# A change to a kernel

A Trainium2 kernel in raw Bass. Each change is traced through the code before it is run; then its result is given, and at the end why.

## The inputs

From the reference program:

~~~python
kernel_name = 'mk_decoder_preln_d2_seqx_r4_0b3fae'
~~~

The reference program's inputs, by name, type and shape:

~~~text
x: float32 [4, 512, 256]
ctx_768: float32 [4, 1601, 192]
mask_BxS2_bk0: bool [4, 1601]
L0_attn_in_proj_weight: float32 [768, 256]
L0_attn_in_proj_bias: float32 [768]
L0_attn_out_proj_weight: float32 [256, 256]
L0_attn_out_proj_bias: float32 [256]
L0_xattn_W_q: float32 [256, 512]
L0_xattn_W_k: float32 [192, 512]
L0_xattn_W_v: float32 [192, 512]
L0_xattn_W_o: float32 [512, 256]
L0_xattn_b_o: float32 [256]
L0_ffn_Wr: float32 [8, 256]
L0_ffn_A: float32 [8, 64, 256]
L0_ffn_Bw: float32 [8, 256, 64]
L1_attn_in_proj_weight: float32 [768, 256]
L1_attn_in_proj_bias: float32 [768]
L1_attn_gamma: float32 [1, 1, 768]
L1_attn_linear_alpha: float32 [1, 1, 256]
L1_attn_linear_gamma: float32 [1, 1, 256]
L1_attn_out_proj_weight: float32 [256, 256]
L1_attn_out_proj_bias: float32 [256]
L1_xattn_Wq: float32 [256, 1024]
L1_xattn_Wk: float32 [192, 1024]
L1_xattn_Wv: float32 [192, 1024]
L1_xattn_Wo: float32 [1024, 256]
L1_xattn_bo: float32 [256]
L1_ffn_w_gate: float32 [8, 256]
L1_ffn_w_in: float32 [8, 1024, 256]
L1_ffn_w_out: float32 [8, 256, 1024]
~~~

## The kernel

This version passes the check below. Parts that the changes do not touch are left out, as marked.

~~~python
from contextlib import ExitStack, contextmanager
import concourse.bass as bass
from concourse import mybir
F32 = mybir.dt.float32
F32R = mybir.dt.float32r
U8 = mybir.dt.uint8
ALU = mybir.AluOpType
ACT = mybir.ActivationFunctionType
AX = mybir.AxisListType
P = 128
B, S, C = 4, 512, 256
NT = S // P
CK = C // P
H, D = 16, 16
S2, CC = 1601, 192
S2E = S2 + S2 % 2
KT = -(-S2 // P)
TAIL = S2 - (KT - 1) * P
DH = 64
# ... lines 20 to 23 left out
CHUNKS = [(0, 400), (400, 400), (800, 400), (1200, S2E - 1200)]
NC = len(CHUNKS)
VG = [(0, 4), (4, 4), (8, 4), (12, KT - 12)]
def rows_of(kt):
    return P if kt < KT - 1 else TAIL
def raw(ap):
    return ap.bitcast(F32)
class Core:
    def __init__(self, nc, ctx, a, out):
        self.nc, self.a, self.out, self.stages = nc, a, out, 0
        self.x_out = ctx.enter_context(nc.semaphore("x_out"))
        def sb(name, shape, dt=F32):
            return ctx.enter_context(nc.sbuf_tensor(name, shape, dt))
# ... lines 37 to 39 left out
        self.ident = sb("ident", [P, P])
        self.stats = sb("stats", [P, NT, 6])
        self.mv = sb("mv", [P, NT, 2])
        self.std = sb("std", [P, NT])
        self.rstd = sb("rstd", [P, NT])
        self.KA = sb("KA", [P, 2, 2, S2E], F32R)
# ... lines 46 to 62 stand in the diff
        self.rec = sb("rec", [P, 2, NT])
        self.small = sb("small", [P, 512])
        self.tri = sb("tri", [P, E1, E1])
        self.ones = sb("ones", [P, P])
        self.HTs = self.OT
        self.bank = [ctx.enter_context(nc.psum_tensor(f"bank{i}", [P, 512], F32)) for i in range(8)]
    @contextmanager
    def stage(self):
        nc, names = self.nc, []
        self.stages += 1
        def sem(name):
            names.append(nc.alloc_semaphore(f"{name}_{self.stages}"))
            return names[-1]
# ... lines 76 to 79 left out
    def load_inputs(self):
        nc, a = self.nc, self.a
        with self.stage() as (sem, ctx):
            x_in, zeroed, made = sem("x_in"), sem("zeroed"), sem("made")
            block = ctx.enter_context(nc.Block())
            @block.sync
            def _(sp):
                sp.dma_start(self.X[:, :, :], a["x"].rearrange("b (t p) c -> p (b t) c", p=P)).then_inc(x_in, 16)
                sp.wait_ge(x_in, 16)
            @block.gpsimd
            def _(pool):
# ... lines 91 to 97 left out
                pool.affine_select(out=self.tri[:, :, :], in_=self.tri[:, :, :], compare_op=ALU.is_gt, fill=0.0,
                                   base=0, pattern=[[1, E1], [-1, E1]], channel_multiplier=0).then_inc(made, 1)
                pool.memset(self.C0[:, S2:S2E], 0.0).then_inc(made, 1)
                pool.memset(self.C1[:, S2:S2E], 0.0).then_inc(made, 1)
    def cross_constants(self):
        nc = self.nc
        with self.stage() as (sem, ctx):
            made = sem("ones_made")
            block = ctx.enter_context(nc.Block())
# ... lines 107 to 115 stand in the diff
                            dve.tensor_copy(self.KB[DH:DH + 1, par, a, o:o + w], self.small[DH:DH + 1, 0:w]).then_inc(made, 1)
    def store_outputs(self):
        nc = self.nc
        with ExitStack() as ctx:
# ... lines 120 to 122 left out
            def _(sp):
                sp.dma_start(self.out.rearrange("b (t p) c -> p (b t) c", p=P), self.X[:, :, :]).then_inc(x_out, 16)
                sp.wait_ge(x_out, 16)
    def norm(self, b):
        nc = self.nc
        X, Hn, HT = self.X, self.Hn, self.HT
        with self.stage() as (sem, ctx):
# ... lines 130 to 150 left out
            def _(act):
                act.wait_ge(var_ready, 1)
                act.activation(self.rstd[:, :], self.std[:, :], ACT.Sqrt).then_inc(std_ready, 1)
                act.wait_ge(turned, 1)
                act.activation(HT[:, 0, :], self.bank[0][:, :], ACT.Copy).then_inc(std_ready, 1)
            @block.tensor
            def _(pe):
                pe.wait_ge(rows_ready, NT)
                for k in range(CK):
                    for t in range(NT):
                        last = pe.transpose(self.bank[k][:, t * P:(t + 1) * P], Hn[:, t, k * P:(k + 1) * P], self.ident[:, :])
                    last.then_inc(turned, 1)
    def stacked(self, h, keys):
        if h < 8:
            t = self.KB if keys else self.KA
            flat = t[:, :, :, :].rearrange("p a h n -> p (a h n)")
            return flat[0:3 * D + 1, h * S:(h + 1) * S]
        if keys:
            return self.SK1[0:3 * D + 1, (h - 8) * S:(h - 7) * S]
        t = self.QA if h < 12 else self.QB
        return t[:, :, :, :].rearrange("p a h n -> p (a h n)")[0:3 * D + 1, (h % 4) * S:(h % 4 + 1) * S]
    def self_project(self, b):
        nc, a, HT, bank = self.nc, self.a, self.HT, self.bank
        w = self.W[:, 0:CK * 3 * C].rearrange("p (k n) -> p k n", k=CK)
        full = self.W[:, 2048:3072].rearrange("p (r n) -> p r n", r=2)
        bcol = self.W[:, 3072:3076]
# ... lines 177 to 207 stand in the diff
            def _(pe):
                pe.wait_ge(w_in, 16)
                for i in range(4):
                    if i >= 2:
                        pe.wait_ge(full_ready, i - 1)
                    for k in range(CK):
                        last = pe.matmul(bank[i % 2][:, :], w[:, k, i * P:(i + 1) * P], HT[:, k, :],
                                         start=(k == 0), stop=(k == CK - 1))
                    last.then_inc(q_ready, 1)
                for t in range(NT):
                    for k in range(CK):
                        last = pe.matmul(bank[2 + t][:, 0:C], HT[:, k, t * P:(t + 1) * P], w[:, k, 2 * C:3 * C],
# ... lines 220 to 222 left out
            def _(act):
                for i in range(4):
                    act.wait_ge(full_ready, i + 1)
                    act.activation(HI[:, i, :], full[:, i % 2, :], ACT.Copy).then_inc(hi_ready, 1)
            @block.vector
            def _(dve):
# ... lines 229 to 240 left out
                for t in range(NT):
                    dve.wait_ge(q_ready, 5 + t)
                    dve.tensor_tensor(self.SV[:, t, :, 0:D], bank[2 + t][:, 0:C].rearrange("p (h d) -> p h d", h=H),
                                      vbias.rearrange("p (h d) -> p h d", h=H), ALU.add).then_inc(v_done, 1)
    def self_attend(self, b):
        nc, bank = self.nc, self.bank
        SPAN = S + (NT - 1) * P
        relq = self.W[:, 0:SPAN]
        relk = self.W[:, SPAN:2 * SPAN]
        stripq = self.W[:, 2 * SPAN:4 * SPAN].rearrange("p (r x) -> p r x", r=2)
# ... lines 251 to 256 stand in the diff
        with self.stage() as (sem, ctx):
            rel, sq_ready, sk_ready, sc_ready, biased, probs, used, mx_ready, mx_done, row_ready, row_done, o_step, o_done = (
# ... lines 259 to 265 stand in the diff
                          allow_small_or_imprecise_dtypes=True).then_inc(rel, 1)
                pool.iota(relk, [[1, SPAN]], base=-(NT - 1) * P, channel_multiplier=-1,
                          allow_small_or_imprecise_dtypes=True).then_inc(rel, 1)
            @block.tensor
# ... lines 270 to 275 stand in the diff
                              self.stacked(h, True)[0:2 * D, :], start=True, stop=True).then_inc(mx_ready, 1)
                def max_row(h):
# ... lines 278 to 280 left out
                    for t in range(NT):
                        last = pe.matmul(RB[0:1, t * P:(t + 1) * P], m4[:, h % 2, t:t + 1], ident[:, :],
# ... lines 283 to 343 left out
            def _(dve):
# ... lines 345 to 353 left out
                def normalise(h):
                    o = OB[h % 2][:, 0:NT * (D + 1)].rearrange("p (t d) -> p t d", t=NT)
                    dve.wait_ge(used, NT * (h + 1))
                    dve.reciprocal(rec[:, h % 2, :], o[:, :, D]).then_inc(o_step, 1)
                    dve.wait_ge(o_step, h + 1)
                    dve.tensor_tensor(A[:, :, h * D:(h + 1) * D], o[:, :, 0:D],
                                      rec[:, h % 2, :].unsqueeze(2).to_broadcast([P, NT, D]), ALU.mult).then_inc(o_done, 1)
                for m in range(AHEAD):
                    maxima(m)
                for n in range(N):
# ... lines 364 to 369 left out
                    if n + AHEAD < N:
                        maxima(n + AHEAD)
                    if n >= 6 and n % NT == 2:
                        normalise((n - 6) // NT)
                normalise(H - 1)
    def project_out(self, b, w_dram, bias_dram, gamma_dram=None):
# ... lines 376 to 382 stand in the diff
            block = ctx.enter_context(nc.Block())
            @block.sync
            def _(sp):
                sp.dma_start(w, w_dram.rearrange("(k p) n -> p k n", p=P)).then_inc(w_in, 16)
                sp.dma_start(bias, bias_dram.partition_broadcast(P)).then_inc(b_in, 16)
                if gamma_dram is not None:
                    sp.dma_start(gamma, gamma_dram.partition_broadcast(P)).then_inc(b_in, 16)
            @block.tensor
            def _(pe):
                for k in range(CK):
                    for t in range(NT):
                        last = pe.transpose(bank[k][:, t * P:(t + 1) * P], A[:, t, k * P:(k + 1) * P], self.ident[:, :])
# ... lines 395 to 397 left out
                for t in range(NT):
                    for k in range(CK):
                        last = pe.matmul(bank[2 + t][:, 0:C], HT[:, k, t * P:(t + 1) * P], w[:, k, :],
# ... lines 401 to 403 left out
            def _(act):
                for k in range(CK):
                    act.wait_ge(turned, k + 1)
                    act.activation(HT[:, k, :], bank[k][:, :], ACT.Copy).then_inc(copied, 1)
            @block.vector
            def _(dve):
                dve.wait_ge(b_in, 16 if gamma_dram is None else 32)
                n = 0
                for t in range(NT):
# ... lines 413 to 417 left out
                    if gamma_dram is not None:
                        dve.tensor_tensor(out[:, t % 2, :], out[:, t % 2, :], gamma, ALU.mult).then_inc(step, 1)
                        n += 1
                        dve.wait_ge(step, n)
                    dve.tensor_tensor(x, out[:, t % 2, :], x, ALU.add).then_inc(step, 1)
                    n += 1
# ... lines 424 to 431 stand in the diff
        wk = W[:, 2 * inner:4 * inner].rearrange("p (k n) -> p k n", k=2)
        wv = W[:, 4 * inner:6 * inner].rearrange("p (k n) -> p k n", k=2)
        wo = W[:, 6 * inner:8 * inner].rearrange("p (j n) -> p j n", j=pairs)
        qscale = self.small[:, 0:1]
        keybias = self.small[:, 16:16 + KT]
# ... lines 437 to 469 stand in the diff
            k_high, q_high, k_twice, q_twice = sem("x_khigh"), sem("x_qhigh"), sem("x_ktwice"), sem("x_qtwice")
            block = ctx.enter_context(nc.Block())
            def wait_job(eng, job):
                i = place[job]
                eng.wait_ge(job_done[i % 2], i // 2 + 1)
            @block.sync
            def _(sp):
# ... lines 477 to 488 left out
                for p in range(pairs):
                    par = p % 2
# ... lines 491 to 493 left out
                    sp.dma_start(raw(QB[0:DH, par, 0, :]), raw(QA[0:DH, par, 0, :])).then_inc(q_twice, 16)
                    sp.dma_start(raw(QB[0:DH, par, 1, :]), raw(QA[DH:P, par, 1, :])).then_inc(q_twice, 16)
                    sp.wait_ge(k_high, NC * (p + 1))
                    sp.dma_start(raw(KA[DH:P, par, 0, :]), raw(KA[0:DH, par, 0, :])).then_inc(k_twice, 16)
                    sp.dma_start(raw(KA[0:DH, par, 1, :]), raw(KA[DH:P, par, 1, :])).then_inc(k_twice, 16)
            @block.gpsimd
            def _(pool):
                pool.wait_ge(bo_in, 16)
# ... lines 502 to 507 stand in the diff
                    kind, p, c = x
                    i = place[x]
                    J = JB[i % 2]
                    if i >= 2:
                        pe.wait_ge(job_done[i % 2], i // 2)
                    if kind == "k":
                        o, w = CHUNKS[c]
                        pe.matmul(J[:, 0:w], wk[:, 0, p * P:(p + 1) * P], C0[:, o:o + w], start=True, stop=False)
                        last = pe.matmul(J[:, 0:w], wk[0:CC - P, 1, p * P:(p + 1) * P], C1[:, o:o + w], start=False, stop=True)
                    elif kind == "q":
                        for k in range(CK):
                            last = pe.matmul(J[:, :], wq[:, k, p * P:(p + 1) * P], HT[:, k, :], start=(k == 0), stop=(k == CK - 1))
                    elif kind == "v":
                        t0, n = VG[c]
                        for t in range(t0, t0 + n):
                            r, o = rows_of(t), (t - t0) * P
                            pe.matmul(J[0:r, o:o + P], C0[:, t * P:t * P + r], wv[:, 0, p * P:(p + 1) * P], start=True, stop=False)
                            last = pe.matmul(J[0:r, o:o + P], C1[:, t * P:t * P + r], wv[0:CC - P, 1, p * P:(p + 1) * P],
                                             start=False, stop=True)
                    elif kind == "row":
# ... lines 528 to 539 stand in the diff
                    last.then_inc(job_ready[i % 2], 1)
                def maxima(j, i):
                    par, h, t, (o, w) = j // 2 % 2, j % 2, i // NC, CHUNKS[i % NC]
                    rows = slice(0, DH) if h == 0 else slice(DH, P)
                    m = NT * NC * j + i
                    if m >= 2:
                        pe.wait_ge(mx_done, m - 1)
                    pe.matmul(MB[m % 2][:, 0:w], QA[rows, par, h, t * P:(t + 1) * P], KA[rows, par, h, o:o + w],
                              start=True, stop=True).then_inc(mx_ready, 1)
                def maxima_inputs(j):
                    p = j // 2
                    wait_job(pe, ("q", p, 0))
                    wait_job(pe, ("k", p, NC - 2))
                    wait_job(pe, ("k", p, NC - 1))
                pe.wait_ge(w_in, 16 * 6)
                pe.wait_ge(c_in, 32)
# ... lines 556 to 596 stand in the diff
            @block.scalar
            def _(act):
                def job(x):
# ... lines 600 to 606 stand in the diff
                        o, w = CHUNKS[c]
                        if c == 0 and p >= 2:
                            act.wait_ge(sc_ready, 2 * KT * (p - 1))
                        act.activation(KA[0:DH, par, 0, o:o + w], J[0:DH, 0:w], ACT.Copy)
                        act.activation(KA[DH:P, par, 1, o:o + w], J[DH:P, 0:w], ACT.Copy).then_inc(k_high, 1)
                    elif kind == "q":
                        act.activation(QA[0:DH, par, 0, :], J[0:DH, :], ACT.Copy, scale=qscale[0:DH])
                        act.activation(QA[DH:P, par, 1, :], J[DH:P, :], ACT.Copy, scale=qscale[DH:P]).then_inc(q_high, 1)
# ... lines 615 to 647 stand in the diff
            def _(dve):
                steps = [0]
                def link(ins):
                    steps[0] += 1
                    ins.then_inc(o_step, 1)
                    dve.wait_ge(o_step, steps[0])
                def job(x):
                    kind, p, c = x
                    i, par = place[x], p % 2
                    J = JB[i % 2]
                    if kind == "k":
                        o, w = CHUNKS[c]
                        dve.wait_ge(k_high, NC * p + c + 1)
                        dve.tensor_tensor(KB[0:DH, par, 0, o:o + w], J[0:DH, 0:w], KA[0:DH, par, 0, o:o + w], ALU.subtract)
                        dve.tensor_tensor(KB[0:DH, par, 1, o:o + w], J[DH:P, 0:w], KA[DH:P, par, 1, o:o + w],
                                          ALU.subtract).then_inc(job_done[i % 2], 1)
                    elif kind == "q":
                        dve.wait_ge(q_high, p + 1)
                        dve.scalar_tensor_tensor(QA[DH:P, par, 0, :], J[0:DH, :], qscale[0:DH], QA[0:DH, par, 0, :],
# ... lines 667 to 672 stand in the diff
                        x2 = X[:, b * NT + 2 * c:b * NT + 2 * c + 2, :]
                        dve.tensor_tensor(x2, J[:, :].rearrange("p (t n) -> p t n", t=2), x2, ALU.add)\
                           .then_inc(job_done[i % 2], 1)
                def maxima(j, i):
                    o, w = CHUNKS[i % NC]
# ... lines 678 to 681 left out
                    if masked:
                        dve.tensor_tensor_reduce(MB[m % 2][:, 0:w], MB[m % 2][:, 0:w], maskadd[:, o:o + w], 1.0, -BIG,
                                                 ALU.add, ALU.max, out).then_inc(mx_done, 1)
                    else:
                        dve.tensor_reduce(out, MB[m % 2][:, 0:w], AX.X, ALU.max).then_inc(mx_done, 1)
                def maxima_end(j):
                    dve.wait_ge(mx_done, NT * NC * (j + 1))
# ... lines 689 to 703 stand in the diff
                    link(dve.tensor_copy(maskadd, mask_rows))
                    link(dve.tensor_reduce(allowed, maskadd, AX.X, ALU.max))
                    link(dve.tensor_copy(keybias, mask_cols))
                    link(dve.tensor_scalar(maskadd, maskadd, -1.0, BIG, ALU.add, ALU.mult))
                    link(dve.tensor_scalar(maskadd, maskadd, allowed, None, ALU.mult))
                    link(dve.tensor_scalar(keybias, keybias, -1.0, BIG, ALU.add, ALU.mult))
                    link(dve.tensor_scalar(keybias, keybias, allowed, None, ALU.mult))
                    dve.tensor_scalar(qscale, allowed, DH ** -0.5, None, ALU.mult).then_inc(prep, 1)
                else:
                    dve.memset(qscale, DH ** -0.5).then_inc(prep, 1)
# ... lines 714 to 733 stand in the diff
        rows, G = logits.shape[0], logits.shape[1]
        scratch = self.HTs[0:rows]
        n = G * E1 * E1
        more = scratch[:, 0:n].rearrange("p (g e j) -> p g e j", g=G, e=E1)
        same = scratch[:, n:2 * n].rearrange("p (g e j) -> p g e j", g=G, e=E1)
# ... lines 739 to 741 left out
        other = logits.unsqueeze(2).to_broadcast(full)
# ... lines 743 to 756 left out
    def mixture0(self, b):
        nc, a, HT, Hn, X, bank, W = self.nc, self.a, self.HT, self.Hn, self.X, self.bank, self.W
# ... lines 759 to 762 left out
        WB = W[:, 2560:2560 + CK * C].rearrange("p (k n) -> p k n", k=CK)
# ... lines 764 to 767 left out
        with self.stage() as (sem, ctx):
# ... lines 769 to 773 left out
            def _(sp):
                sp.dma_start(wr, a["wr0T"].rearrange("(k p) e -> p k e", p=P)).then_inc(w_in, 16)
                sp.dma_start(wa, a["A0"].rearrange("(k p) n -> p k n", p=P)).then_inc(w_in, 16)
                sp.dma_start(wb, a["B0T"].rearrange("(k p) n -> p k n", p=P)).then_inc(w_in, 16)
            @block.gpsimd
            def _(pool):
                for t in range(NT):
                    x = X[:, b * NT + t, :]
                    pool.tensor_tensor(x, x, Hn[:, t, :], ALU.add).then_inc(based, 1)
# ... lines 783 to 803 left out
            def _(act):
                act.wait_ge(to_exp, 1)
                act.activation(exps[:, 1], exps[:, 0], ACT.Exp).then_inc(from_exp, 1)
                act.wait_ge(wb_ready, 1)
                act.activation(WB, bank[2][:, :].rearrange("p (k n) -> p k n", k=CK), ACT.Copy).then_inc(wb_done, 1)
            @block.vector
            def _(dve):
                steps = [0]
                def link(ins):
                    steps[0] += 1
                    ins.then_inc(step, 1)
                    dve.wait_ge(step, steps[0])
# ... lines 816 to 829 left out
                for t in range(NT):
                    x = X[:, b * NT + t, :]
                    dve.wait_ge(y_ready, t + 1)
                    dve.tensor_tensor(x, bank[3 + t][:, 0:C], x, ALU.add).then_inc(step, 1)
    def attention1(self, b):
        nc, a, HT, bank, W = self.nc, self.a, self.HT, self.bank, self.W
        w = W[:, 0:CK * 3 * C].rearrange("p (k n) -> p k n", k=CK)
        bias = W[:, 1536:1536 + 3 * C]
        gamma = W[:, 2304:2304 + 3 * C]
        alpha = self.bias[:, 0:C]
# ... lines 840 to 846 stand in the diff
        sc = self.small[:, 0:R * B].rearrange("p (r s) -> p r s", s=B)[:, :, 0:b + 1]
        pr = self.small[:, R * B:2 * R * B - R].rearrange("p (r s) -> p r s", s=B - 1)
        m = self.bias[:, 512:512 + R]
        full = [P, R, b + 1]
        with self.stage() as (sem, ctx):
            w_in, b_in, y_ready, step, to_exp, from_exp = (
                sem("t_w"), sem("t_b"), sem("t_y"), sem("t_step"), sem("t_toexp"), sem("t_fromexp"))
            block = ctx.enter_context(nc.Block())
            @block.sync
            def _(sp):
                sp.dma_start(w, a["w1_in"].rearrange("(k p) n -> p k n", p=P)).then_inc(w_in, 16)
                sp.dma_start(bias, a["b1_in"].partition_broadcast(P)).then_inc(b_in, 16)
                sp.dma_start(gamma, a["gamma1"].partition_broadcast(P)).then_inc(b_in, 16)
                sp.dma_start(alpha, a["alpha1"].partition_broadcast(P)).then_inc(b_in, 16)
            @block.tensor
            def _(pe):
                pe.wait_ge(w_in, 16)
                for t in range(NT):
                    for o, n, J in ((0, 2 * C, bank[2 * t]), (2 * C, C, bank[2 * t + 1])):
                        for k in range(CK):
                            last = pe.matmul(J[:, 0:n], HT[:, k, t * P:(t + 1) * P], w[:, k, o:o + n],
                                             start=(k == 0), stop=(k == CK - 1))
                    last.then_inc(y_ready, 1)
            @block.scalar
            def _(act):
                act.wait_ge(to_exp, 1)
                act.activation(sc, sc, ACT.Exp, scale=D ** -0.5).then_inc(from_exp, 1)
            @block.vector
            def _(dve):
# ... lines 876 to 879 left out
                def link(ins):
                    done(ins)
                    dve.wait_ge(step, steps[0])
# ... lines 883 to 904 left out
                for s in range(b + 1):
                    dst = A if s == 0 else prod[s % 2]
                    link(dve.tensor_tensor(dst.rearrange("p (r d) -> p r d", d=D), Vb[s].rearrange("p (r d) -> p r d", d=D),
                                           sc[:, :, s].unsqueeze(2).to_broadcast([P, R, D]), ALU.mult))
                    if s > 0:
                        link(dve.tensor_tensor(A, A, dst, ALU.add))
                done(dve.tensor_tensor(self.Hn[:, :, :], self.Hn[:, :, :], alpha.unsqueeze(1).to_broadcast([P, NT, C]), ALU.mult))
    def expert_products(self):
        nc, a, bank, W = self.nc, self.a, self.bank, self.W
# ... lines 914 to 920 stand in the diff
        with self.stage() as (sem, ctx):
            in0, in1, ready, taken = sem("w_in0"), sem("w_in1"), sem("w_ready"), sem("w_taken")
            block = ctx.enter_context(nc.Block())
            @block.sync
            def _(sp):
                for e in range(E1):
                    if e >= 2:
                        sp.wait_ge(ready, e - 1)
                    sp.dma_start(first[e % 2], a["w_in1"][e].rearrange("(k p) n -> p k n", p=P)).then_inc((in0, in1)[e % 2], 16)
                    sp.dma_start(second[e % 2], a["w_out1T"][e].rearrange("(k p) n -> p k n", p=P)).then_inc((in0, in1)[e % 2], 16)
            @block.tensor
            def _(pe):
                for e in range(E1):
# ... lines 934 to 936 left out
                    for m in range(CK):
                        for k in range(KF):
                            last = pe.matmul(bank[e % 2][:, m * C:(m + 1) * C], first[e % 2][:, k, m * P:(m + 1) * P],
# ... lines 940 to 942 left out
            def _(act):
                for e in range(E1):
                    act.wait_ge(ready, e + 1)
                    act.activation(WE[:, :, e, :], bank[e % 2][:, :].rearrange("p (k n) -> p k n", k=CK), ACT.Copy).then_inc(taken, 1)
    def mixture1(self, b):
        nc, a, HT, X, bank, W = self.nc, self.a, self.HT, self.X, self.bank, self.W
        WE = W[:, 0:CK * E1 * C].rearrange("p (k n) -> p k n", k=CK)
# ... lines 950 to 952 left out
        YB = bank[2:6]
# ... lines 954 to 958 left out
            def _(sp):
                sp.dma_start(wg, a["wg1T"].rearrange("(k p) e -> p k e", p=P)).then_inc(w_in, 16)
# ... lines 961 to 977 left out
            def _(act):
                act.wait_ge(to_exp, 1)
                act.activation(eout, ein, ACT.Exp).then_inc(from_exp, 1)
# ... lines 981 to 983 left out
                def link(ins):
                    steps[0] += 1
                    ins.then_inc(step, 1)
                    dve.wait_ge(step, steps[0])
# ... lines 988 to 1005 left out
    def run(self):
# ... lines 1007 to 1016 left out
            self.mixture0(b)
        for b in range(B):
# ... lines 1019 to 1025 stand in the diff
        self.expert_products()
        for b in range(B):
            self.norm(b)
# ... lines 1029 to 1068 left out
~~~

## The check

Each version is built for the chip and then run in the instruction-level simulator with its race detector on. The run must end, and the outputs must be finite and agree with the reference within bounds. A version can fail by a data race, a semaphore race, a deadlock, NaN or inf, wrong values, a read of memory that it has not written, or a refusal by the build. The simulator fills memory that was never written with NaN and refuses most reads of bytes that still belong to an earlier tile.

## Change 1, to the kernel above

~~~diff
--- before.py
+++ after.py
@@ -46,17 +46,19 @@
         self.KB = sb("KB", [DH + 1, 2, 2, S2E], F32R)
         self.QA = sb("QA", [P, 2, 2, S], F32R)
         self.QB = sb("QB", [DH + 1, 2, 2, S], F32R)
-        self.V = sb("V", [P, 2, KT, 2, DH + 1])
-        self.PR = sb("PR", [P, 4, S])
-        self.On = sb("On", [P, 2, NT, P])
+        self.V = sb("V", [P, 2, KT, 2, DH])
+        self.SV = self.V[:, :, :, :, :].rearrange("p a k h d -> p (a k h d)")[:, 0:NT * H * (D + 1)].rearrange(
+            "p (t h d) -> p t h d", t=NT, h=H)
+        self.PR = sb("PR", [P, 6, S])
+        self.ACC = sb("ACC", [P, 2, 2, S])
+        self.On = self.ACC[:, :, 0, :].rearrange("p a (t n) -> p a t n", t=NT)
         self.OT = sb("OT", [P, 1024])
         self.C0 = sb("C0", [P, S2E])
         self.C1 = sb("C1", [CC - P, S2E])
         self.W = sb("W", [P, 8192])
-        self.HI = sb("HI", [P, 4, S], F32R)
+        self.HI = self.KA[:, :, :, :].rearrange("p a h n -> p (a h n)")[:, 8 * S:12 * S].rearrange("p (i n) -> p i n", i=4)
         self.LO = sb("LO", [P, 4, S], F32R)
         self.SK1 = sb("SK1", [P, 8 * S], F32R)
-        self.SV = sb("SV", [P, NT, H, D + 1])
         self.bias = sb("bias", [P, 3 * C])
         self.mx = sb("mx", [P, 2, NT, NC])
         self.m4 = sb("m4", [P, 2, NT])
@@ -107,9 +109,7 @@
             @block.vector
             def _(dve):
                 dve.memset(self.small[DH:DH + 1, :], 1.0).then_inc(made, 1)
-                dve.memset(self.V[:, :, :, :, DH:DH + 1].rearrange("p a k h o -> p (a k h) o"), 1.0).then_inc(made, 1)
-                dve.wait_ge(made, 2)
-                dve.memset(self.SV[:, :, :, D:D + 1].rearrange("p t h o -> p (t h) o"), 1.0).then_inc(made, 1)
+                dve.wait_ge(made, 1)
                 for par in range(2):
                     for a in range(2):
                         for o, w in CHUNKS:
@@ -177,31 +177,19 @@
         vbias = self.bias[:, 0:C]
         HI, LO = self.HI, self.LO
         with self.stage() as (sem, ctx):
-            w_in, b_in, ones, q_ready, full_ready, hi_ready, lo_ready, v_done, stacked = (
+            w_in, b_in, ones, q_ready, full_ready, hi_ready, lo_ready, v_done = (
                 sem("sp_w"), sem("sp_b"), sem("sp_ones"), sem("sp_q"), sem("sp_full"), sem("sp_hi"), sem("sp_lo"),
-                sem("sp_v"), sem("sp_stacked"))
+                sem("sp_v"))
             block = ctx.enter_context(nc.Block())
             @block.sync
             def _(sp):
                 sp.dma_start(w, a["w0_in"].rearrange("(k p) n -> p k n", p=P)).then_inc(w_in, 16)
                 sp.dma_start(bcol, a["b0_cols"]).then_inc(b_in, 16)
                 sp.dma_start(vbias, a["b0_in"][2 * C:3 * C].partition_broadcast(P)).then_inc(b_in, 16)
-                n = 0
-                for i in (0, 2, 1, 3):
-                    keys, g = i // 2, i % 2
-                    sp.wait_ge(lo_ready, i + 1)
-                    for r in range(8):
-                        dst = self.stacked(8 * g + r, keys)
-                        src = slice(D * r, D * (r + 1))
-                        second = HI if keys else LO
-                        third = LO if keys else HI
-                        sp.dma_start(raw(dst[0:D]), raw(HI[src, i, :])).then_inc(stacked, 16)
-                        sp.dma_start(raw(dst[D:2 * D]), raw(second[src, i, :])).then_inc(stacked, 16)
-                        sp.dma_start(raw(dst[2 * D + 1:3 * D + 1]), raw(third[src, i, :])).then_inc(stacked, 16)
-                        n += 3
-                sp.wait_ge(stacked, 16 * n)
             @block.gpsimd
             def _(pool):
+                pool.memset(self.SV[:, :, :, D:D + 1].rearrange("p t h o -> p (t h) o"), 1.0).then_inc(ones, 1)
+                pool.wait_ge(ones, 1)
                 for h in range(H):
                     pool.memset(raw(self.stacked(h, True)[2 * D:2 * D + 1]), 1.0).then_inc(ones, 1)
             @block.tensor
@@ -251,6 +239,7 @@
         stripk = self.W[:, 4 * SPAN:6 * SPAN].rearrange("p (r x) -> p r x", r=2)
         PR, V, A, m4, rec, ident = self.PR, self.SV, self.Hn, self.m4, self.rec, self.ident
         slopes = [2.0 ** (-(i + 1) / 2) for i in range(H)]
+        HI, LO = self.HI, self.LO
         N = H * NT
         AHEAD, LAG = 6, 2
         SB, MB, OB, RB = bank[0:3], bank[3:5], bank[5:7], bank[7]
@@ -259,7 +248,16 @@
                 sem("sa_rel"), sem("sa_sq"), sem("sa_sk"), sem("sa_scores"), sem("sa_biased"), sem("sa_probs"),
                 sem("sa_used"), sem("sa_mxready"), sem("sa_mxdone"), sem("sa_rowready"), sem("sa_rowdone"),
                 sem("sa_ostep"), sem("sa_odone"))
-            block = ctx.enter_context(nc.Block())
+            stacked = [sem(f"sa_stacked{h}") for h in range(H)]
+            block = ctx.enter_context(nc.Block())
+            @block.sync
+            def _(sp):
+                for h in range(H):
+                    g, src = h // 8, slice(D * (h % 8), D * (h % 8 + 1))
+                    for keys, parts in ((False, (HI, LO, HI)), (True, (HI, HI, LO))):
+                        dst = self.stacked(h, keys)
+                        for part, row in zip(parts, (0, D, 2 * D + 1)):
+                            sp.dma_start(raw(dst[row:row + D]), raw(part[src, 2 * keys + g, :])).then_inc(stacked[h], 16)
             @block.gpsimd
             def _(pool):
                 pool.iota(relq, [[-1, SPAN]], base=(NT - 1) * P, channel_multiplier=1,
@@ -270,6 +268,8 @@
             def _(pe):
                 def maxima(m):
                     h, t = m // NT, m % NT
+                    if t == 0:
+                        pe.wait_ge(stacked[h], 16 * 6)
                     if m >= 2:
                         pe.wait_ge(mx_done, m - 1)
                     pe.matmul(MB[m % 2][:, :], self.stacked(h, False)[0:2 * D, t * P:(t + 1) * P],
@@ -376,7 +376,7 @@
         nc, a, A, HT, X, bank = self.nc, self.a, self.Hn, self.HT, self.X, self.bank
         w = self.W[:, 0:CK * C].rearrange("p (k n) -> p k n", k=CK)
         bias, gamma = self.bias[:, 0:C], self.bias[:, C:2 * C]
-        out = self.On[:, 0, :, :].rearrange("p t n -> p (t n)").rearrange("p (r n) -> p r n", r=2)
+        out = self.ACC[:, 0, 0, :].rearrange("p (r n) -> p r n", r=2)
         with self.stage() as (sem, ctx):
             w_in, b_in, turned, copied, y_ready, step = (
                 sem("po_w"), sem("po_b"), sem("po_turned"), sem("po_copied"), sem("po_y"), sem("po_step"))
@@ -424,8 +424,9 @@
     def cross_attention(self, b, heads, names, masked):
         nc, a, bank = self.nc, self.a, self.bank
         X, HT, C0, C1 = self.X, self.HT, self.C0, self.C1
-        KA, KB, QA, QB, V, PR, On, OT = self.KA, self.KB, self.QA, self.QB, self.V, self.PR, self.On, self.OT
-        mx, m4, rec, ident = self.mx, self.m4, self.rec, self.ident
+        KA, KB, QA, QB, V, PR, ACC = self.KA, self.KB, self.QA, self.QB, self.V, self.PR, self.ACC
+        OT, RD = self.OT[:, 0:S], self.OT[:, S:2 * S]
+        mx, m4, ident, ones = self.mx, self.m4, self.ident, self.ones
         inner, pairs = heads * DH, heads // 2
         W = self.W
         wq = W[:, 0:CK * inner].rearrange("p (k n) -> p k n", k=CK)
@@ -437,33 +438,41 @@
         maskadd = W[:, 4096:4096 + S2] if masked else None
         mask_rows = W[:, 6000:6000 + (S2 + 3) // 4 + 1].bitcast(U8)[:, 0:S2] if masked else None
         mask_cols = W[:, 6500:6504].bitcast(U8)[:, 0:KT] if masked else None
-        SB, MB, OB, JB = bank[0:2], bank[2:4], bank[4:6], bank[6:8]
+        SB, OB, MB, JB = bank[0:3], bank[3], bank[4:6], bank[6:8]
+        TP = 2 * KT
+        RING = 6
         def before():
             return [("k", 0, c) for c in range(NC)] + [("q", 0, 0)] + [("v", 0, g) for g in range(len(VG))]
-        def at(j, t):
-            p, first, jobs = j // 2, j % 2 == 0, []
-            if first and p + 1 < pairs:
-                if t < NC:
-                    jobs.append(("k", p + 1, t))
-                if t == NC:
+        def at(p, t):
+            jobs = []
+            if p >= 1 and t in (2, 3, 4):
+                jobs.append([("sum", p - 1, 0), ("out", p - 1, 0), ("out", p - 1, 1)][t - 2])
+            if p + 1 < pairs:
+                if t < 2:
+                    jobs += [("k", p + 1, 2 * t), ("k", p + 1, 2 * t + 1)]
+                if t == 2:
                     jobs.append(("q", p + 1, 0))
-            if not first and p + 1 < pairs and t in (1, 2, 3, 4):
-                jobs.append(("v", p + 1, t - 1))
-            if first and p >= 1 and t in (5, 7, 8):
-                jobs.append([("turn", p - 1, 0), ("out", p - 1, 0), ("out", p - 1, 1)][(5, 7, 8).index(t)])
-            if t == 11 and j + 1 < heads:
-                jobs.append(("row", j + 1, 0))
+                if 5 <= t < 5 + len(VG):
+                    jobs.append(("v", p + 1, t - 5))
+                if t in (9, 12):
+                    jobs.append(("row", 2 * p + (2 if t == 9 else 3), 0))
             return jobs
-        after = [("turn", pairs - 1, 0), ("out", pairs - 1, 0), ("out", pairs - 1, 1)]
-        order = before() + [("row", 0, 0)] + [x for j in range(heads) for t in range(KT + 1) for x in at(j, t)] + after
+        first = [("row", 0, 0), ("row", 1, 0)]
+        after = [("sum", pairs - 1, 0), ("out", pairs - 1, 0), ("out", pairs - 1, 1)]
+        order = before() + first + [x for p in range(pairs) for t in range(KT + 1) for x in at(p, t)] + after
         place = {x: i for i, x in enumerate(order)}
-        def chunks_at(j, t):
-            return range(2 * (t - 1), 2 * t) if 1 <= t <= 8 and j + 1 < heads else ()
+        def chunks_at(p, t):
+            if p + 1 == pairs or not 3 <= t <= 10:
+                return ()
+            return [(2 * p + 2 + i // (NT * NC), i % (NT * NC)) for i in range(4 * (t - 3), 4 * (t - 2))]
+        def sums_done(n):
+            p, t, h = n // TP, n % TP // 2, n % 2
+            return 2 * (KT - 1) * p + 2 * (max(t, 1) - 1) + h + 1
         with self.stage() as (sem, ctx):
             w_in, c_in, m_in, bo_in, prep, x_based = (
                 sem("x_win"), sem("x_cin"), sem("x_min"), sem("x_boin"), sem("x_prep"), sem("x_based"))
-            sc_ready, probs, used, o_step, o_done = (
-                sem("x_scores"), sem("x_probs"), sem("x_used"), sem("x_ostep"), sem("x_odone"))
+            sc_ready, probs, used, o_step, o_done, summed, normed = (
+                sem("x_scores"), sem("x_probs"), sem("x_used"), sem("x_ostep"), sem("x_odone"), sem("x_summed"), sem("x_normed"))
             mx_ready, mx_done, m_ready = sem("x_mxready"), sem("x_mxdone"), sem("x_mready")
             job_ready = [sem("x_job0"), sem("x_job1")]
             job_done = [sem("x_done0"), sem("x_done1")]
@@ -502,6 +511,19 @@
                 for t in range(NT):
                     x = X[:, b * NT + t, :]
                     pool.tensor_tensor(x, x, self.bias[:, 0:C], ALU.add).then_inc(x_based, 1)
+                for p in range(pairs):
+                    if p >= 2:
+                        i = place[("sum", p - 2, 0)]
+                        pool.wait_ge(job_ready[i % 2], i // 2 + 1)
+                    for t in range(1, KT):
+                        for h in range(2):
+                            n, r = TP * p + 2 * t + h, rows_of(t)
+                            acc = ACC[0:r, p % 2, h, :]
+                            pool.wait_ge(probs, n + 1)
+                            if t >= 2:
+                                pool.wait_ge(summed, sums_done(n) - 2)
+                            other = acc if t >= 2 else PR[0:r, (n - 2) % RING, :]
+                            pool.tensor_tensor(acc, other, PR[0:r, n % RING, :], ALU.add).then_inc(summed, 1)
             @block.tensor
             def _(pe):
                 def job(x):
@@ -528,12 +550,12 @@
                         pe.wait_ge(m_ready, p + 1)
                         for t in range(NT):
                             last = pe.matmul(J[0:1, t * P:(t + 1) * P], m4[:, p % 2, t:t + 1], ident[:, :], start=True, stop=True)
-                    elif kind == "turn":
-                        pe.wait_ge(o_done, 2 * p + 2)
-                        for t in range(NT):
-                            last = pe.transpose(J[:, t * P:(t + 1) * P], On[:, p % 2, t, :], ident[:, :])
+                    elif kind == "sum":
+                        pe.wait_ge(summed, 2 * (KT - 1) * (p + 1))
+                        for h in range(2):
+                            last = pe.matmul(J[h * DH:(h + 1) * DH, :], ones[:, 0:DH], ACC[:, p % 2, h, :], start=True, stop=True)
                     else:
-                        wait_job(pe, ("turn", p, 0))
+                        pe.wait_ge(normed, p + 1)
                         for t in range(2):
                             q = 2 * c + t
                             last = pe.matmul(J[:, t * C:(t + 1) * C], OT[:, q * P:(q + 1) * P], wo[:, p, :], start=True, stop=True)
@@ -556,41 +578,42 @@
                 for x in before():
                     job(x)
                 maxima_inputs(0)
-                for i in range(NT * NC):
-                    maxima(0, i)
-                job(("row", 0, 0))
-                for j in range(heads):
-                    p, par, h = j // 2, j // 2 % 2, j % 2
+                for j in range(2):
+                    for i in range(NT * NC):
+                        maxima(j, i)
+                for x in first:
+                    job(x)
+                for p in range(pairs):
+                    par = p % 2
                     for t in range(KT + 1):
-                        if t < KT:
-                            n, r = KT * j + t, rows_of(t)
+                        for h in range(2 if t < KT else 0):
+                            n, r = TP * p + 2 * t + h, rows_of(t)
                             if t == 0:
-                                wait_job(pe, ("row", j, 0))
+                                wait_job(pe, ("row", 2 * p + h, 0))
                                 pe.wait_ge(q_twice, 32 * (p + 1))
                                 pe.wait_ge(k_twice, 32 * (p + 1))
-                            if n >= 2:
-                                pe.wait_ge(probs, n - 1)
-                            pe.matmul(SB[n % 2][0:r, :], KA[:, par, h, t * P:t * P + r], QA[:, par, h, :], start=True, stop=False)
-                            pe.matmul(SB[n % 2][0:r, :], KB[:, par, h, t * P:t * P + r], QB[:, par, h, :],
+                            if n >= 3:
+                                pe.wait_ge(probs, n - 2)
+                            pe.matmul(SB[n % 3][0:r, :], KA[:, par, h, t * P:t * P + r], QA[:, par, h, :], start=True, stop=False)
+                            pe.matmul(SB[n % 3][0:r, :], KB[:, par, h, t * P:t * P + r], QB[:, par, h, :],
                                       start=False, stop=True).then_inc(sc_ready, 1)
-                        if t == 1 and j + 1 < heads and h == 1:
-                            maxima_inputs(j + 1)
-                        for i in chunks_at(j, t):
-                            maxima(j + 1, i)
-                        for x in at(j, t):
+                        for x in at(p, t):
                             job(x)
+                        if t == 3 and p + 1 < pairs:
+                            maxima_inputs(2 * p + 2)
+                        for x in chunks_at(p, t):
+                            maxima(*x)
                         if t >= 1:
-                            s, n = t - 1, KT * j + t - 1
-                            r = rows_of(s)
-                            pe.wait_ge(probs, n + 1)
-                            if j >= 2 and s == 0:
-                                pe.wait_ge(o_done, j - 1)
+                            s, r = t - 1, rows_of(t - 1)
+                            n = TP * p + 2 * s
+                            pe.wait_ge(probs, n + 2)
+                            if p >= 1 and s == 0:
+                                pe.wait_ge(o_done, p)
                             if s % NT == 0:
                                 wait_job(pe, ("v", p, s // NT))
-                            for q in range(NT):
-                                last = pe.matmul(OB[j % 2][:, q * (DH + 1):(q + 1) * (DH + 1)], PR[0:r, n % 4, q * P:(q + 1) * P],
-                                                 V[0:r, par, s, h, :], start=(s == 0 and q == 0), stop=(s == KT - 1),
-                                                 skip_group_check=True)
+                            for h in range(2):
+                                last = pe.matmul(OB[h * DH:(h + 1) * DH, :], V[0:r, par, s, h, :], PR[0:r, (n + h) % RING, :],
+                                                 start=(s == 0), stop=(s == KT - 1))
                             last.then_inc(used, 1)
                 for x in after:
                     job(x)
@@ -600,7 +623,7 @@
                     kind, p, c = x
                     i, par = place[x], p % 2
                     J = JB[i % 2]
-                    if kind == "out":
+                    if kind in ("out", "sum"):
                         return
                     act.wait_ge(job_ready[i % 2], i // 2 + 1)
                     if kind == "k":
@@ -615,33 +638,40 @@
                     elif kind == "v":
                         t0, n = VG[c]
                         if p >= 2:
-                            act.wait_ge(used, 2 * KT * (p - 1))
+                            act.wait_ge(used, KT * (p - 1))
                         r = rows_of(t0)
                         act.activation(V[0:r, par, t0:t0 + n, :, 0:DH].rearrange("p t h d -> p (t h) d"),
                                        J[0:r, 0:n * P].rearrange("p (th d) -> p th d", d=DH), ACT.Copy).then_inc(job_done[i % 2], 1)
                     elif kind == "row":
                         act.activation(QB[DH:DH + 1, p // 2 % 2, p % 2, :], J[0:1, :], ACT.Copy, scale=-1.0)\
                            .then_inc(job_done[i % 2], 1)
-                    else:
-                        if p >= 1:
-                            wait_job(act, ("out", p - 1, 0))
-                            wait_job(act, ("out", p - 1, 1))
-                        act.activation(OT[:, 0:S], J[:, :], ACT.Copy).then_inc(job_done[i % 2], 1)
+                def copy_outputs(p):
+                    act.wait_ge(used, KT * (p + 1))
+                    if p >= 1:
+                        wait_job(act, ("out", p - 1, 0))
+                        wait_job(act, ("out", p - 1, 1))
+                    act.activation(OT, OB[:, :], ACT.Copy).then_inc(o_done, 1)
                 act.wait_ge(prep, 1)
                 for x in before():
                     job(x)
-                job(("row", 0, 0))
-                for j in range(heads):
+                for x in first:
+                    job(x)
+                for p in range(pairs):
                     for t in range(KT + 1):
-                        if t < KT:
-                            n, r = KT * j + t, rows_of(t)
-                            if n >= 4:
-                                act.wait_ge(used, n - 3)
+                        for h in range(2 if t < KT else 0):
+                            n, r = TP * p + 2 * t + h, rows_of(t)
+                            if n >= RING:
+                                m = n - RING
+                                act.wait_ge(used, KT * (m // TP) + m % TP // 2 + 1)
+                                act.wait_ge(summed, sums_done(m))
                             act.wait_ge(sc_ready, n + 1)
-                            act.activation(PR[0:r, n % 4, :], SB[n % 2][0:r, :], ACT.Exp,
+                            act.activation(PR[0:r, n % RING, :], SB[n % 3][0:r, :], ACT.Exp,
                                            bias=keybias[0:r, t:t + 1] if masked else 0.0).then_inc(probs, 1)
-                        for x in at(j, t):
+                        if t == 0 and p >= 1:
+                            copy_outputs(p - 1)
+                        for x in at(p, t):
                             job(x)
+                copy_outputs(pairs - 1)
                 for x in after:
                     job(x)
             @block.vector
@@ -667,6 +697,14 @@
                                                  ALU.mult, ALU.subtract)
                         dve.scalar_tensor_tensor(QA[0:DH, par, 1, :], J[DH:P, :], qscale[DH:P], QA[DH:P, par, 1, :],
                                                  ALU.mult, ALU.subtract).then_inc(job_done[i % 2], 1)
+                    elif kind == "sum":
+                        dve.wait_ge(job_ready[i % 2], i // 2 + 1)
+                        if p >= 1:
+                            dve.wait_ge(normed, p)
+                        dve.reciprocal(RD, J[:, :]).then_inc(job_done[i % 2], 1)
+                        wait_job(dve, x)
+                        dve.wait_ge(o_done, p + 1)
+                        dve.tensor_tensor(OT, OT, RD, ALU.mult).then_inc(normed, 1)
                     elif kind == "out":
                         dve.wait_ge(job_ready[i % 2], i // 2 + 1)
                         dve.wait_ge(x_based, NT)
@@ -689,15 +727,6 @@
                     if j >= 2:
                         dve.wait_ge(job_ready[place[("row", j - 2, 0)] % 2], place[("row", j - 2, 0)] // 2 + 1)
                     dve.tensor_reduce(m4[:, j % 2, :], mx[:, j % 2, :, :], AX.X, ALU.max).then_inc(m_ready, 1)
-                def normalise(j):
-                    p, h = j // 2, j % 2
-                    o = OB[j % 2][:, 0:NT * (DH + 1)].rearrange("p (t d) -> p t d", t=NT)
-                    dve.wait_ge(used, KT * (j + 1))
-                    link(dve.reciprocal(rec[:, j % 2, :], o[:, :, DH]))
-                    if p >= 2:
-                        wait_job(dve, ("turn", p - 2, 0))
-                    dve.tensor_tensor(On[:, p % 2, :, h * DH:(h + 1) * DH], o[:, :, 0:DH],
-                                      rec[:, j % 2, :].unsqueeze(2).to_broadcast([P, NT, DH]), ALU.mult).then_inc(o_done, 1)
                 if masked:
                     allowed = self.small[:, 1:2]
                     dve.wait_ge(m_in, 32)
@@ -714,20 +743,18 @@
                 dve.wait_ge(prep, 1)
                 for x in before():
                     job(x)
-                for i in range(NT * NC):
-                    maxima(0, i)
-                maxima_end(0)
-                for j in range(heads):
+                for j in range(2):
+                    for i in range(NT * NC):
+                        maxima(j, i)
+                    maxima_end(j)
+                for p in range(pairs):
                     for t in range(KT + 1):
-                        if t == 1 and j >= 1:
-                            normalise(j - 1)
-                        for i in chunks_at(j, t):
-                            maxima(j + 1, i)
-                        for x in at(j, t):
+                        for x in at(p, t):
                             job(x)
-                        if t == 9 and j + 1 < heads:
-                            maxima_end(j + 1)
-                normalise(heads - 1)
+                        for j, i in chunks_at(p, t):
+                            maxima(j, i)
+                            if i == NT * NC - 1:
+                                maxima_end(j)
                 for x in after:
                     job(x)
     def top2(self, dve, link, logits, gates, exp_in, exp_out, to_exp, from_exp):
@@ -840,7 +867,7 @@
         Kb = [W[:, 4096 + 1024 * i:5120 + 1024 * i] for i in range(B)]
         vflat = self.V[:, :, :, :, :].rearrange("p a k h d -> p (a k h d)")
         Vb = [vflat[:, 1024 * i:1024 * (i + 1)] for i in range(3)] + [self.C0[:, 0:1024]]
-        q1 = self.On[:, :, :, :].rearrange("p a t n -> p (a t n)")
+        q1 = self.ACC[:, 0, :, :].rearrange("p h n -> p (h n)")
         prod = [self.PR[:, 2 * i:2 * i + 2, :].rearrange("p r n -> p (r n)") for i in range(2)]
         A = self.Hn[:, :, :].rearrange("p t n -> p (t n)")
         R = NT * H
@@ -914,7 +941,7 @@
         KF = F1 // P
         WE = W[:, 0:CK * E1 * C].rearrange("p (k e n) -> p k e n", k=CK, e=E1)
         vflat = self.V[:, :, :, :, :].rearrange("p a k h d -> p (a k h d)")
-        pflat = self.PR[:, :, :].rearrange("p r n -> p (r n)")
+        pflat = self.PR[:, 0:4, :].rearrange("p r n -> p (r n)")
         first = [W[:, 4096:6144], vflat[:, 0:2048]]
         second = [W[:, 6144:8192], pflat]
         first, second = ([x.rearrange("p (k n) -> p k n", k=KF) for x in y] for y in (first, second))
@@ -1019,7 +1046,6 @@
             self.norm(b)
             self.attention1(b)
             self.project_out(b, self.a["w1_out"], self.a["b1_out"], self.a["gamma2"])
-        self.cross_constants()
         for b in range(B):
             self.norm(b)
             self.cross_attention(b, 16, ("xq1", "xk1", "xv1", "xo1", "xb1"), False)
~~~

### Trace

1. Hunks in order.
- Constructor: V loses its ones column; SV, HI and On become views of V, KA and ACC; PR gets 6 slots; ACC is new.
- `cross_constants`: the V and SV memsets go, and the wait becomes 1.
- `self_project`: the stacking DMAs leave; Pool memsets SV's ones column.
- `self_attend`: 96 stacking DMAs on 16 semaphores, and a PE wait per head.
- `project_out`: `out` moves into ACC.
- `cross_attention`: both heads of a pair run together; banks are SB 0-2, OB 3, MB 4-5, JB 6-7; Pool sums PR into ACC; a "sum" job replaces "turn"; semaphores `summed` and `normed` are added.
- `attention1` and `expert_products`: new view sources.
- `run`: the second `cross_constants` goes.

2. Views. S2E=1602, so flat KA has 6408 columns. HI takes 4096..6143. `stacked(h, False)` for h<8 takes KA columns 0..4095, so there is no overlap. V has 2·13·2·64=3328 columns; SV needs 4·16·17=1088, `Vb` needs 3072, and `first[1]` needs 2048. All fit. ACC[:,0] gives 1024 for `q1`, and `out` gets 512 as 2×256. The space change in words is -52+1024+2048-1024-2048-1088=-1140, a shrink.

3. Ones for the self values. Does anyone set SV[..., D] now? Pool does, in every `self_project`, on bytes disjoint from the DVE's `[..., 0:D]`. It runs again for each b, so a cross stage overwriting V does no harm. The reader is in the next stage. The stage's closing lines are left out; consecutive stages already pass data this way.

4. Removed second `cross_constants`. It refreshed V, SV and KB row 64. In the stages behind that call the first two have no reader of that ones column. KB row 64: `stacked` touches rows 0..48, and cross jobs write 0:DH. `attention1` and `expert_products` use W, V, C0, PR, ACC, Hn, HT, bias and small. No printed line writes row 64. In the remaining call, `made` reaches 1 from the small memset, which closes `dve.wait_ge(made, 1)`.

5. Stacking DMAs. For queries, rows 0, 16 and 33 get HI, LO, HI; for keys, HI, HI, LO. The removed code gave the same. The source index `2 * keys + g` matches the old i = keys·2+g. Head 0 makes six DMAs, 96 on `stacked[0]`; PE waits for `16 * 6`, the full total. The Trainium skill's DMA page says only the full count means landed, and this wait is full. Row 32 is not a target of these DMAs. Head 15 is awaited too, at m=60, so all six of each head are collected before the scores, which follow the maxima.

6. Job order. Before: k 0-3, q 4, v 5-8, rows 9 and 10. For p=0: t=0 and 1 give k(1,·), t=2 q, t=5..8 v, t=9 row 2, t=12 row 3. For p=1, t=2 gives sum(0) then q(2); t=3 and 4 give out(0,·). Chunks at t=3..10 give 8·4=32 = 2·16 maxima; head 2p+2 ends at t=6, before its row at 9; head 2p+3 ends at t=10, before 12. PE runs jobs before chunks at each t, and the DVE likewise, so the orders agree. Inputs are awaited at t=3, after q at t=2.

7. PR ring. n=6 (t=3, h=0) reuses slot 0 from m=0: used 1 and `sums_done(0)` = 0+0+0+1 = 1. Pool's first sum (t=1, h=0) reads PR slots 0 and 2, so value 1 frees slot 0. For m=1 the value is 2, right. For m=2 (t=1, h=0) it is 1, right. m=4 (t=2, h=0) gives 3, the third sum. Across pairs, n=26 has m=20 (t=10): used 11, summed 19; sums through t=9 are 18, so 19 is t=10, h=0. Correct. Can Act be stuck at n=6? It needs PE's s=0 at t=1, which needs probs 2 and v(0,0); both precede.

8. Pool accumulation. At t=2, h=0: wait `sums_done - 2` = 1, the sum at t=1 of the same head. This semaphore wait is there, so the read of acc is ordered. At t=12 r is 65, rows 65..127 keep sums through t=11, and all 128 rows were written at t=1. For p=2 Pool waits for `job_ready` of sum(0), meaning PE has read ACC[:,0]. Both inputs are in SBUF, so GpSimd may run it.

9. OB. V[0:r,...] (r×64) against PR (r×512) writes bank 3, partitions 0-63 or 64-127. Does head 1's start wipe head 0? The PSUM page limits the clear to the bank times the written quadrants; 0-1 and 2-3 are separate. `skip_group_check` is gone; within each half there is now one plain group, s=0 start to s=12 stop. How the group check treats two halves of a bank is not printed. `used` goes up on the second matmul, and matmuls complete in program order, so 13 per pair covers both.

10. OB evacuation. Act at p=1, t=0 runs two exponentials, then waits for used 13; PE issued that at the end of pair 0. PE's s=0 of pair 1 waits for o_done 1. No cycle and no bank overlap.

11. Normalising. PE's sum(0) waits for summed 24 = 2·12·1. ones[:,0:64] against ACC gives the sum on each 64-row half, matching OB's layout. The DVE takes reciprocal into RD, waits for its own completion through `wait_job`, waits for o_done 1, multiplies OT, and raises normed. PE's "out" waits for normed p+1. Act's next copy into OT waits for both out jobs. Who writes `self.ones`? Load lines 91-97 are left out, so that is not visible; the tensor already existed.

12. Deadlock at the tail. For the last pair no rows or chunks are issued; Act's `copy_outputs(pairs - 1)` waits for used 13·pairs, issued before PE's `after`. DVE's sum waits for o_done = pairs, which follows. Pool's last sums need only probs. For pair p at t=3, Pool needs job_ready of sum(p-2), issued in pair p-1 at t=2. It closes.

13. V and KA reuse. v(p) waits for used 13·(p-1), pairs 0..p-2 finished. k(p) waits for sc_ready 26·(p-1), the same set. Each job's `job_done` is raised once, by Act for v and row, by the DVE for k, q, sum and out, and PE's wait before job i+2 keeps them ordered.

14. Weighing. No fault stands in the printed lines. The riskiest new access is Act's overwriting of a PR slot that Pool still sums, closed by `act.wait_ge(summed, sums_done(m))`. What remains open is the group check's handling of two half-bank groups and the unseen fill of `ones`. The forecast is that the version passes.

Verdict before the run: it passes the check (chance of passing: 80 in 100).

### Result

The version passed the check.

## Why change 1 passed

A near version failed with a data race:

~~~text
RaceCondition: Serialization hazard (Pool instruction with Q7 core 2 writing SBUF partitions 32-47 then Pool instruction with Q7 core 0 writing SBUF partitions 32-47): the earlier instruction is Pool instruction #13 and engine Pool is only synchronized with Pool instructions through #12 when the current instruction issues; two Q7 cores both reading, or both writing, the same 16 SBUF partitions at the same time can corrupt data and hang the Pool engine (seen on trn2 hardware). Make the Pool engine wait for the earlier instruction's completion before it issues the current one.
Earlier instruction:
[cut]
~~~

From that version to this one:

~~~diff
--- before.py
+++ after.py
@@ -190,4 +190,5 @@
             def _(pool):
                 pool.memset(self.SV[:, :, :, D:D + 1].rearrange("p t h o -> p (t h) o"), 1.0).then_inc(ones, 1)
+                pool.wait_ge(ones, 1)
                 for h in range(H):
                     pool.memset(raw(self.stacked(h, True)[2 * D:2 * D + 1]), 1.0).then_inc(ones, 1)
~~~

The easiest place to break was the Pool stream in `self_project`. The change moves SV's ones memset from the Vector engine to Pool, in front of the loop of row memsets.

The SV memset spans all 128 partitions from 0, so core 2 writes partitions 32-47. Each loop memset writes `[2 * D:2 * D + 1]`, one row starting at partition 32. Cores count from the operand's start, so core 0 serves it, within partitions 32-47.

The bytes differ (SV lies in V, the rows in KB or SK1), but the hazard goes by partition. The message states the rule: two cores must not both write the same 16 partitions at once. The Trainium skill's GPSIMD page adds that consecutive Pool instructions are no barrier between cores.

`pool.wait_ge(ones, 1)` closes it: only the SV memset can have raised `ones` by then, so the loop starts after it completes. The near version lacks just that line and reports core 2, then core 0, on 32-47. The two instructions' text is cut, so the pair is likely the SV memset and the first row memset.

In the earlier kernel the loop stood alone; its memsets all start at partition 32, so core 0 serves each.

On a chip. No chip run of this version is shown, and a pass in the simulator leaves that open.

The trace in hindsight. The forecast was right, but step 3, which decided this place, passed over the real risk. It closed the new Pool memset by "bytes disjoint from the DVE's" and never looked at the Pool memsets behind it; the deciding `pool.wait_ge(ones, 1)` appears nowhere in the trace. Step 14 accordingly named the PR ring as riskiest.

Step 4, "No printed line writes row 64", is false: `dve.tensor_copy(self.KB[DH:DH + 1, par, a, o:o + w], ...)` in `cross_constants` does. Its conclusion that nothing printed later overwrites that row stands.

Step 12 misplaces two Pool waits: the last sums also wait for `summed`, not only `probs`, and the wait for `job_ready` of sum(p-2) stands before Pool's loop over t, not at t=3. Its conclusion that the waits close is not touched.

Steps 3 and 11 left open unseen lines: the stage's closing and the fill of `ones`. The pass settles for the simulator both of these and step 9's doubt about two half-bank groups in OB.

To carry over. When a memset moves to Pool ahead of other Pool instructions, compare the cores that each uses, counted from its start partition, on every shared 16-partition group, and look for a completion wait between them even where the bytes differ.
